# A change to a kernel

A Trainium2 kernel in raw Bass for eight cores. Each change is traced through the code before it is run; then its result is given, and at the end why.

## The inputs

From the reference program:

~~~python
kernel_name = 'mk_vit_tower_d1_tok_img256_r4_ca8fe8'
~~~

The reference program's inputs, by name, type and shape, before any split over the cores:

~~~text
x: float32 [16, 1, 224, 224]
L0_tok_W: float32 [64, 64]
L0_tok_b: float32 [64]
L0_attn_Wk: float32 [64, 64]
L0_attn_Wq: float32 [64, 64]
L0_attn_Wv: float32 [64, 64]
L0_attn_Wlr: float32 [64, 1]
L0_attn_blr: float32 [1]
L0_attn_Ws: float32 [2, 64, 64]
L0_attn_bs: float32 [2, 64]
L0_ffn_ln1_w: float32 [64]
L0_ffn_ln2_w: float32 [64]
L0_ffn_wq: float32 [64, 64]
L0_ffn_wk: float32 [32, 64]
L0_ffn_wv: float32 [32, 64]
L0_ffn_wo: float32 [64, 64]
L0_ffn_router_w: float32 [8, 64]
L0_ffn_w1: float32 [8, 170, 64]
L0_ffn_w2: float32 [8, 64, 170]
L0_ffn_w3: float32 [8, 170, 64]
~~~

## The kernel

This version passes the check below. Parts that the changes do not touch are left out, as marked.

~~~python
from contextlib import ExitStack
import numpy as np
import concourse.bass as bass
from concourse import mybir
F32 = mybir.dt.float32
F32R = mybir.dt.float32r
BF16 = mybir.dt.bfloat16
ALU = mybir.AluOpType
ACT = mybir.ActivationFunctionType
AX = mybir.AxisListType
IMAGES = 16
CORES = 8
OWN = IMAGES // CORES
# ... lines 14 to 17 left out
D = 64
# ... lines 19 to 26 left out
PAIR_W = 2 * MAIN + TAIL_W
CHUNKS = [(0, 4), (4, 7)]
HALF = IMAGES * TOK // 2
WIDE = 512
GROUP_W = [WIDE] * (HALF // WIDE) + [HALF % WIDE]
GROUPS = len(GROUP_W)
GROUP_AT = [sum(GROUP_W[:g]) for g in range(GROUPS)]
CHUNK = 128
BANK = 512
def key_chunks(qt):
    keys, n = (qt + 1) * TP, -(-(qt + 1) * TP // BANK)
# ... lines 38 to 44 left out
C_ID = 0
# ... lines 46 to 59 left out
C_ALL = C_RANK + NT * NE
F_TOK, F_KV, F_W1, F_W1T, F_KT, F_COLS = 0, D, 3 * D, 4 * D, 5 * D, 7 * D
F_BTOK, F_B0, F_B1, F_BLR, F_WLR = range(F_COLS, F_COLS + 5)
F_ALL = F_COLS + 5
def shape_constants():
    c = np.zeros((128, C_ALL), np.float32)
    c[:, C_ID:C_ID + 128] = np.eye(128)
    c[:TP, C_MASK:C_MASK + TP] = np.triu(np.full((TP, TP), NEG), 1)
    for out in range(3):
        for r in range(128):
            part, d = (r % 64) // 16, r % 16
            src = (out * 2 + r // 64) * HD + d
            low = part % 2 if out < 2 else part // 2
# ... lines 73 to 99 left out
class Steps:
    def __init__(self, eng, sem):
        self.eng, self.sem, self.start, self.n, self.base = eng, sem, 0, 0, 0
    def round(self, i, per, done=0):
        self.n, self.base = done, self.start + i * per
    def link(self, ins):
        self.n += 1
        ins.then_inc(self.sem, 1)
        self.eng.wait_ge(self.sem, self.base + self.n)
def vit_block(nc, A):
    ctx = ExitStack()
    with ctx:
# ... lines 112 to 115 left out
        con = sb("con", [128, C_ALL])
# ... lines 117 to 121 left out
        ident = con[:, C_ID:C_ID + 128]
# ... lines 123 to 156 left out
        st2 = sb("st2", [TP, 8, NT])
        kx = each("kx", [Q_ROWS, NKV, TOK], F32R)
        v1 = each("v1", [TP, NT, NKV, 32])
        mx = each("mx", [TP, NT, 32])
        mx2 = each("mx2", [TP, NT - 4, NH])
        wts = each("wts", [40, TOK], F32R)
        rt = sb("rt", [TP, 8, NT, NE])
        wt = sb("wt", [TP, NT, 40])
        first_room = ExitStack()
        def first(name, shape):
# ... lines 167 to 174 stand in the diff
        x1f = first("x1f", [128, HALF])
        eps_ln = first("eps_ln", [128, 1])
        hsq, logv, rs1 = [[wide(f"{n}_{k}") for k in range(2)] for n in ("hsq", "logv", "rs1")]
        error, dz2f, dsum, dz1f = [wide(n) for n in ("error", "dz2f", "dsum", "dz1f")]
        si2, t2, u2 = [wide(n) for n in ("si2", "t2", "u2")]
        alr_rows = first("alr_rows", [128, 2 * HALF // CHUNK])
        si1, t1, y1 = [[wide(f"{n}_{k}") for k in range(2)] for n in ("si1", "t1", "y1")]
        prod1, sum1 = wide("prod1"), wide("sum1")
        xs_rows = [first(f"xs_rows{k}", [128, 2 * WIDE // CHUNK, 2 * D]) for k in range(2)]
        dz_rows = first("dz_rows", [128, 2 * WIDE // CHUNK, 2 * D])
        mraw = first("mraw", [128, 2 * PAIRS * PAIR_W])
        own_mid = [first(f"own_mid{i}", rows) for i in range(OWN)]
        own_sq = [first(f"own_sq{i}", rows) for i in range(OWN)]
# ... lines 188 to 217 left out
        P = ctx.enter_context(nc.psum_tensor("P", [128, 8, BANK], F32))
        B_GRAD, B_VAR, B_Z1, B_KMV, B_Z2, B_DA, B_DZ2, B_XS = range(8)
# ... lines 220 to 223 left out
        def tok_cols(c):
            t0, t1 = CHUNKS[c]
            return slice(t0 * TP, t1 * TP)
        def width(c):
            return (CHUNKS[c][1] - CHUNKS[c][0]) * TP
        def in_turn(order, **stages):
            for name in order:
                next(stages[name], None)
            for stage in stages.values():
# ... lines 233 to 242 left out
        signals = {
            "loaded": "each of FIRST_LOADS has landed",
            "own_in": "the patch weights and this core's own patches have landed",
            **{f"patch_in{k}": f"sync: part {k} of all images' patches has landed" for k in range(PATCH_LOADS)},
            "later_loaded": "each of LATER_LOADS has landed",
            "pool_set": "Pool: one memset done (Pool's own order)",
            "first_set": "Pool: the memsets that the first stage reads are done",
            "set_done": "Pool: the remaining memsets are done",
            "dve_steps": "DVE: one step of a chain of dependent DVE instructions done",
            "bias_ps": "PE: mean of the patch bias",
            "fold_w_ps": "PE: both layers' weights folded with the key projection",
            "less0_ps": "PE: Wk with feature 0's row taken off the others",
            "centre_ready": "DVE: centred patch weights and bias",
            "fw_ready": "DVE: the folded first-pass weights",
            "masks_ready": "DVE: selection, identity and causal mask copies",
            "high_parts": "ACT: high part of weight block n (SPLIT)",
            "weights_split": "DVE: low part of weight block n (SPLIT)",
            "hc_ps": "PE: centred tokens of group g",
            "hsq_ready": "ACT: their squares",
            "var_ps": "PE: variance of each token, on every feature's row",
            "log_ready": "ACT: ln(variance + eps)",
            "rs1_ready": "ACT: 1 / standard deviation",
            "x1f_ready": "DVE: normalised tokens, over the group's patches",
            "own_ps": "PE: own image's tokens, token-major",
            "own_saved": "ACT: the same in SBUF",
            "own_var": "DVE: their variance",
            "own_rstd": "Pool: their 1 / standard deviation",
            "own_ready": "DVE: own image's normalised tokens",
# ... lines 271 to 283 stand in the diff
            "dsum_ready": "DVE: the same with the skip path's part",
            "pool_steps": "Pool: one step of layer 1's slope",
            "slope1_ready": "Pool: layer 1's slope",
            "dz1_ready": "DVE: layer 1's gradient, feature-major",
            "xs_turned": "PE: tokens (odd counts), silu of layer 1 (even counts) turned to rows",
            "xs_saved": "ACT: those rows in SBUF",
            "alr_ready": "ACT: tanh of the learning-rate logits",
            "dz_turned": "PE: a layer's gradient turned to rows",
            "dz_saved": "DVE: those rows times the learning rate",
            "grad_ps": "PE: group g added to the weight gradients",
            "gsum_ready": "DVE: gradient sums in SBUF",
            "gfold_ps": "PE: weight and bias gradients",
            "nws_ready": "DVE: updated weights and biases",
            "wz_ps": "PE: Wq times layer 1's new weights",
            "wz_pair_ready": "DVE: the same, block diagonal for two images",
            "w1_pair_ready": "DVE: layer 2's new weights, block diagonal",
            "query_ps": "PE: queries",
            "recall1_ps": "PE: layer 1's pre-activation",
            "recall_silu1": "ACT: its silu",
            "a1_ready": "DVE: layer 1's output",
            "recall2_ps": "PE: layer 2's pre-activation",
            "recall_silu2": "ACT: its silu",
            "recalled": "DVE: layer 2's output",
            "recalled_ps": "PE: the same turned to token rows",
            "qx_zero": "Pool: rows below the queries zeroed, then the normalised inputs x2",
            "smax_ps": "PE: one block of masked scores",
            "smax_read": "DVE: its row maximum",
            "max_ready": "DVE: all row maxima of an image",
            "mxt_ps": "PE: a chunk's maxima as rows",
            "mrow_act": "ACT: one head's maxima row, chunk 0",
            "mrow_dve": "DVE: one head's maxima row, chunk 1",
            "st_ps": "PE: two heads' shifted scores, keys on partitions",
            "exp_done": "ACT: their exponentials",
            "diag_done": "Pool: future keys of a diagonal block zeroed",
            "pv_ps": "PE: a piece's weighted values and sums",
            "pv_saved": "ACT: a chunk of them in SBUF",
            "den_ps": "PE: each head's sum on all its rows",
            "den_log": "ACT: ln of the sum",
            "rden_ready": "ACT: 1 / sum",
            "yn_ready": "DVE: attention output of a chunk",
            "wo_ps": "PE: output projection",
            "wo_used": "DVE: the residual sum",
            "var_post": "DVE: its mean square + eps",
            "rstd_post": "Pool: its 1 / root mean square",
            "rest_ready": "DVE: all residual terms but the experts",
            "post_steps": "DVE: one step of the chain in after()",
            "route_steps": "DVE: one step of the chain in route()",
            "xd2_ready": "DVE: the experts' input, each token twice",
            "xd2_ps": "PE: the same turned to features",
            "xmh_ready": "ACT: its high part",
            "xm_ready": "DVE: high | low parts",
            "logit_ps": "PE: router logits",
            "logit_read": "DVE: logits less their maximum",
            "exp_r": "ACT: their exponentials",
            "wt_ready": "DVE: the experts' weights by token",
            "wt_ps": "PE: the same turned to rows",
            "wth_ready": "ACT: their high part",
            "wts_ready": "DVE: high | low parts",
            "h1_ps": "PE: w1 products of a block",
            "silu_done": "ACT: their silu",
            "h3_ps": "PE: w3 products of a block",
            "hh_ready": "DVE: silu times w3 products",
            "bw_ps": "PE: a pair's routing weights on its rows",
            "bw_saved": "ACT: the same in SBUF",
            "y_ps": "PE: w2 products of a pair",
            "z_ready": "DVE: w2 products times routing weights",
            "z_added": "Pool: pairs summed so far (4 a chunk)",
            "fold_ps": "PE: both experts of each pair summed, token rows",
            "out_ready": "DVE: a chunk of the output",
            "out_sent": "sync: a chunk's DMA done",
        }
        S = {name: sem(name) for name in signals}
        in_memory = {
            "pre_steps": "DVE: one step of the chain in memory()",
            "xc_ready": "DVE: centred tokens",
# ... lines 359 to 361 left out
            "rstd_pre": "ACT: 1 / standard deviation, with and without the RMS norm's part",
            "xd_ready": "DVE: the attention's input, each token twice",
        }
        SM = [{name: sem(f"{name}_{i}") for name in in_memory} for i in range(OWN)]
        in_prepare = {
            "xd_ps": "PE: the same turned to features",
            "xh_ready": "ACT: its high part",
            "xs_ready": "DVE: high | low parts",
            "qk_ps": "PE: queries and keys of a chunk, then values",
            "rope_read": "DVE: a chunk's two products with cos and sin",
            "rope_done": "DVE: their sum",
            "qkh_ready": "ACT: its high part",
            "qkl_ready": "DVE: its low part",
            "v_high": "ACT: a key head's values, product of the high parts",
            "v_saved": "DVE: the values",
            "spread0_ps": "PE: chunk 0 of two heads' rows",
            "spread1_ps": "PE: chunk 1 of two heads' rows",
            "rows0_ready": "chunk 0 of those rows in SBUF",
            "rows1_ready": "chunk 1 of those rows in SBUF",
# ... lines 381 to 395 left out
        def spread_rows(eng, copy, i, o, c):
            dst, first, b = kx[i] if o == 2 else qx[i], 0 if o == 2 else 2 * o, spread_bank(i, o) + c
# ... lines 398 to 405 left out
        for k in range(2 * PAIRS):
            part = slice(k * PAIR_W, (k + 1) * PAIR_W)
# ... lines 408 to 415 left out
        def _(sp):
            for dst, src in FIRST_LOADS:
                sp.dma_start(dst, src).then_inc(S["loaded"], 16)
            for k in range(PATCH_LOADS):
                a, b = load_columns(k)
                sp.dma_start(x1f[:, a:b], A["patches"][:, a:b]).then_inc(S[f"patch_in{k}"], 16)
# ... lines 422 to 432 left out
        def _(pool):
# ... lines 434 to 452 left out
            def slope1(g):
                w, k = GROUP_W[g], g % 2
                pool.wait_ge(S["t1_ready"], g + 1)
                nc.gpsimd.tensor_tensor(prod1[:, 0:w], t1[k][:, 0:w], si1[k][:, 0:w],
                                        ALU.mult).then_inc(S["pool_steps"], 1)
                nc.gpsimd.tensor_tensor(sum1[:, 0:w], t1[k][:, 0:w], si1[k][:, 0:w],
                                        ALU.add).then_inc(S["pool_steps"], 1)
                pool.wait_ge(S["pool_steps"], 2 * g + 2)
                nc.gpsimd.tensor_tensor(y1[k][:, 0:w], sum1[:, 0:w], prod1[:, 0:w],
                                        ALU.subtract).then_inc(S["slope1_ready"], 1)
# ... lines 463 to 473 left out
            def prepare(i):
                if i:
# ... lines 476 to 480 left out
                    for k in range(OWN):
                        scale = st[k][:, 3, :].unsqueeze(2).broadcast_to(rows)
                        nc.gpsimd.tensor_tensor(x2[k][:], xc[k][:], scale, ALU.mult).then_inc(S["qx_zero"], 1)
# ... lines 484 to 489 left out
            def scores(i):
                for n, (kb, q0, q1) in enumerate(PIECES):
# ... lines 492 to 512 left out
            def experts(j):
                for n in range(27):
                    if n % 3 == 2 and n > 2:
# ... lines 516 to 526 left out
                        ins = nc.gpsimd.tensor_tensor(zacc[:, cols], before, zz[:, g % 2, 0:w], ALU.add)
                        ins.then_inc(S["z_added"], 2 if p == 1 else 1)
# ... lines 529 to 532 left out
        def _(pe):
            mm = nc.tensor.matmul
            def transposes(src, rows, b, ready):
                for c, (t0, t1) in enumerate(CHUNKS):
                    for t in range(t0, t1):
                        last = nc.tensor.transpose(P[0:rows, b + c, (t - t0) * TP:(t - t0 + 1) * TP],
                                                   src(t), ident[0:TP, 0:TP])
# ... lines 540 to 542 left out
            mm(P[:, 4, 0:1], con[:, C_MEAN:C_MEAN + 128], fraw[:, F_BTOK:F_BTOK + 1],
               start=True, stop=True).then_inc(S["bias_ps"], 1)
            for l in range(2):
                last = mm(P[:, 5, l * D:(l + 1) * D], fraw[0:D, F_KT:F_KT + 2 * D], ws[0:D, l, 0:D], start=True, stop=True)
            last.then_inc(S["fold_w_ps"], 1)
            mm(P[0:D, 6, 0:D], con[0:D, C_LESS0:C_LESS0 + D], fraw[0:D, F_KV:F_KV + D],
               start=True, stop=True).then_inc(S["less0_ps"], 1)
            def tiled(b, lhs, rhs, ready):
                for t in range(NT):
                    last = mm(P[0:TP, b, t * D:(t + 1) * D], lhs(t), rhs, start=True, stop=True)
# ... lines 553 to 558 left out
            def product(bank, weights, moving, g, first=True, last=True):
                return mm(P[:, bank, 0:GROUP_W[g]], weights, moving, start=first, stop=last)
            def centred(g):
# ... lines 562 to 564 left out
                if g >= 4:
                    pe.wait_ge(S["x1f_ready"], g - 3)
                product(g % 4, w_tok, x1f[:, cols_of(g)], g).then_inc(S["hc_ps"], 1)
            def variances(g):
                pe.wait_ge(S["hsq_ready"], g + 1)
                if OWN_FROM + 2 <= g < OWN_FROM + 2 + OWN:
                    pe.wait_ge(S["own_saved"], g - OWN_FROM - 1)
                if g >= 4:
                    pe.wait_ge(S["log_ready"], g - 3)
                product(4 + g % 4, con[:, C_MEAN:C_MEAN + 128], hsq[g % 2][:, 0:GROUP_W[g]], g).then_inc(S["var_ps"], 1)
            pe.wait_ge(S["centre_ready"], 1)
            centred(0)
            for g in range(GROUPS):
                if g + 1 < GROUPS:
                    centred(g + 1)
                if g == 0:
                    pe.wait_ge(S["fw_ready"], 1)
# ... lines 582 to 587 stand in the diff
                                               src[:, j * CHUNK:(j + 1) * CHUNK], ident)
                last.then_inc(S[turned_back], 1)
            def gradient(g):
                pe.wait_ge(S["dz_saved"], 2 * g + 2)
                pe.wait_ge(S["xs_saved"], 2 * g + 2)
                n = 2 * GROUP_W[g] // CHUNK
                for t in range(n):
                    last = mm(P[:, B_GRAD, 0:2 * D], xs_rows[g % 2][:, t, :], dz_rows[:, t, :],
                              start=g == 0 and t == 0, stop=g == GROUPS - 1 and t == n - 1)
                last.then_inc(S["grad_ps"], 1)
            def x1_to_rows(g):
                x = x1f[:, cols_of(g)]
                for j in range(GROUP_W[g] // CHUNK):
                    last = mm(P[:, B_XS, j * CHUNK:(j + 1) * CHUNK], x[:, j * CHUNK:(j + 1) * CHUNK], w_turn,
                              start=True, stop=True)
# ... lines 603 to 652 stand in the diff
                    pe.wait_ge(S["xs_saved"], 2 * g + 1)
                    to_rows(si1[g % 2], g, B_XS, "xs_turned")
            pe.wait_ge(S["gsum_ready"], 1)
            mm(P[:, B_DA, 0:D], wk_less0[0:D, :], gsum[0:D, 0:D], start=True, stop=True)
            mm(P[:, B_DA + 1, 0:D], wk_less0[:], gsum[:, D:2 * D], start=True, stop=True)
            for l in range(2):
                for half in range(2):
                    last = mm(P[half * D:(half + 1) * D, B_DZ1, l:l + 1], gsum[0:1, l * D:(l + 1) * D], ident[0:1, 0:1],
                              start=True, stop=True)
            last.then_inc(S["gfold_ps"], 1)
            pe.wait_ge(S["later_loaded"], 16 * len(LATER_LOADS))
            for c in range(2):
                mm(P[:, QUERY_BANK[c], 0:width(c)], wq_pair[:], xt[:, tok_cols(c)], start=True,
                   stop=True).then_inc(S["query_ps"], 1)
            pe.wait_ge(S["nws_ready"], 1)
            mm(P[:, 0, 0:D], wq_t[:], nws[0:D, 0, 0:D], start=True, stop=True).then_inc(S["wz_ps"], 1)
            weights_split = S["weights_split"]
            def recall():
                pe.wait_ge(S["wz_pair_ready"], 1)
                for c in range(2):
                    mm(P[:, 4 + c, 0:width(c)], wz_pair[:], xt[:, tok_cols(c)], start=True, stop=True).then_inc(S["recall1_ps"], 1)
                pe.wait_ge(S["w1_pair_ready"], 1)
                for c in range(2):
                    pe.wait_ge(S["a1_ready"], c + 1)
                    mm(P[:, 6 + c, 0:width(c)], w1_pair[:], recall_t[:, tok_cols(c)], start=True,
                       stop=True).then_inc(S["recall2_ps"], 1)
                for c, (t0, t1) in enumerate(CHUNKS):
                    pe.wait_ge(S["recalled"], c + 1)
                    for t in range(t0, t1):
                        last = nc.tensor.transpose(P[0:TP, 4 + c, (t - t0) * 128:(t - t0 + 1) * 128],
                                                   recall_t[:, t * TP:(t + 1) * TP], ident)
# ... lines 684 to 689 left out
            def prepare(i):
# ... lines 691 to 697 left out
                for c in range(2):
                    pe.wait_ge(S["xs_ready"], c + 1)
                    for k in range(2):
                        for w in (wah, wal):
                            last = mm(P[0:QK, qk_bank(i, c) + k, 0:width(c)], w[:, k * QK:(k + 1) * QK],
# ... lines 703 to 706 left out
                for t in range(NT):
                    last = mm(P[0:TP, b + 2, t * 2 * NV:(t + 1) * 2 * NV], xs[i][:, t * TP:(t + 1) * TP], wv[:],
# ... lines 709 to 711 left out
                for o in range(3):
                    for c in range(2):
# ... lines 714 to 720 left out
                        bank = spread_bank(i, o) + c
                        mm(P[:, bank, 0:width(c)], sel[0:QK, o, :], qkh[i][:, tok_cols(c)], start=True, stop=False)
                        mm(P[:, bank, 0:width(c)], sel[0:QK, 3 + o, :], qkl[i][:, tok_cols(c)], start=False,
                           stop=True).then_inc(S[f"spread{c}_ps"], 1)
                    yield
            def maxima(i):
# ... lines 727 to 731 left out
                for qt in range(NT):
                    for h in range(NH):
                        for k0, k1 in key_chunks(qt):
# ... lines 735 to 739 left out
                            last = mm(flat[0:TP, o + k0:o + k0 + wide], qx[i][:, h, qt * TP:(qt + 1) * TP],
                                      kx[i][:, h // 2, k0:k0 + wide], start=True, stop=diag >= k1)
                            if diag < k1:
                                last = mm(flat[0:TP, o + diag:o + k1], idb[:],
# ... lines 744 to 758 left out
            def scores(i):
                if i:
                    pe.wait_ge(S["exp_done"], 22)
                def weights(n):
                    kb, q0, q1 = PIECES[n]
                    for hp in range(2):
                        m = 2 * n + hp
                        if n == 0:
                            pe.wait_ge(S["mrow_act"], 4 * i + 2 * hp + 2)
                            pe.wait_ge(S["mrow_dve"], 4 * i + 2 * hp + 2)
                        if m >= 2:
                            pe.wait_ge(S["exp_done"], 22 * i + m - 1)
                        for j in range(2):
                            first_q = min(q0, q1 - LEAST)
                            last = mm(P[0:TP, (m % 2) * 2 + j, 0:q1 - first_q], kx[i][:, hp, kb * TP:(kb + 1) * TP],
                                      qx[i][:, 2 * hp + j, first_q:q1], start=True, stop=True)
                        last.then_inc(S["st_ps"], 1)
                def values(n):
# ... lines 777 to 827 left out
            def experts(j):
                def up(n):
                    c, p, k = n // 12, n // 3 % 4, n % 3
                    m = TAIL_W if k == 2 else MAIN
                    for b, ready, freed in ((2, "h1_ps", "silu_done"), (4, "h3_ps", "hh_ready")):
# ... lines 833 to 845 left out
                        for w in (wmh, wml):
                            last = mm(P[0:m, b + n % 2, 0:width(c)], w[:, o:o + m], xm[j][:, tok_cols(c)],
                                      start=(w is wmh), stop=(w is wml))
                        last.then_inc(S[ready], 1)
                def down(g):
# ... lines 851 to 857 left out
                    mm(P[:, 7, 0:w], selp[:, p, :], wts[j][:, tok_cols(c)], start=True,
# ... lines 859 to 864 left out
                    for e in range(2):
                        mm(P[64 * e:64 * e + 64, 6, 0:w], w2[:, 3 * p + e, :], hh[:, g % 2, e, 0:w], start=True,
                           stop=False)
                    for e in range(2):
                        last = mm(P[64 * e:64 * e + 64, 6, 0:w], w2[64 * e:64 * e + TAIL, 3 * p + 2, :],
# ... lines 870 to 877 left out
            def finish(j):
                for c, (t0, t1) in enumerate(CHUNKS):
# ... lines 880 to 885 left out
                    for t in range(t0, t1):
                        last = mm(fold_out(end, c, t - t0), zacc[:, t * TP:(t + 1) * TP],
                                  con[:, C_FOLD:C_FOLD + 64], start=True, stop=not end)
                    if end:
                        pe.wait_ge(S["z_ready"], 8 * OWN)
                        for t in range(t1 - t0):
                            last = mm(fold_out(end, c, t), zz[:, 1, t * TP:(t + 1) * TP],
                                      con[:, C_FOLD:C_FOLD + 64], start=False, stop=True)
# ... lines 894 to 897 left out
        def _(act):
# ... lines 899 to 907 left out
            def curve(dst, bank, func, bias, scale, w):
                return nc.scalar.activation(dst[:, 0:w], P[:, bank, 0:w], func, bias=bias, scale=scale)
            def rows_saved(dst, first, w, n, skip=0):
# ... lines 911 to 913 left out
                copy(dst[:, 0:m, first + skip:first + D], src[:, :, skip:]).then_inc(S["xs_saved"], 1)
            def squares(g):
                act.wait_ge(S["hc_ps"], g + 1)
                curve(hsq[g % 2], g % 4, ACT.Square, bias_tok[:], 1.0, GROUP_W[g]).then_inc(S["hsq_ready"], 1)
# ... lines 918 to 923 left out
            b_0, b_1 = fraw[:, F_B0:F_B0 + 1], fraw[:, F_B1:F_B1 + 1]
            squares(0)
            for g in range(GROUPS):
                w = GROUP_W[g]
                if g + 1 < GROUPS:
                    squares(g + 1)
                act.wait_ge(S["var_ps"], g + 1)
                if g >= 2:
                    act.wait_ge(S["x1f_ready"], g - 1)
                curve(logv[g % 2], 4 + g % 4, ACT.Ln, eps_ln[:], 1.0, w).then_inc(S["log_ready"], 1)
                act.wait_ge(S["log_ready"], g + 1)
                nc.scalar.activation(rs1[g % 2][:, 0:w], logv[g % 2][:, 0:w], ACT.Exp, scale=-0.5).then_inc(S["rs1_ready"], 1)
# ... lines 936 to 950 stand in the diff
                logits = P[:, B_XS, 0:w].rearrange("p (t f) -> p t f", f=D)[:, :, 0]
                nc.scalar.activation(alr_rows[:, t:t + 2 * w // CHUNK], logits, ACT.Tanh, bias=half_bias[:, 2:3],
                                     scale=0.5).then_inc(S["alr_ready"], 1)
                rows_saved(xs_rows[k], 0, w, 2 * g + 1, skip=1)
                if 1 <= g <= len(SPLIT):
                    high_part(g - 1)
# ... lines 957 to 962 stand in the diff
                    for c in range(2):
                        act.wait_ge(S[given], c + 1)
                        nc.scalar.activation(silu_t[:, tok_cols(c)], P[:, bank + c, 0:width(c)], ACT.Silu,
                                             bias=nws[:, layer, D:D + 1]).then_inc(S[done], 1)
                yield
            def memory(i):
                S = SM[i]
                if not i:
                    nc.scalar.preload_act_table_set("natural_log_exp_and_others")
                act.wait_ge(S["xc_ready"], 1)
# ... lines 973 to 998 left out
            def shift(i):
                act.wait_ge(S["mxt_ps"], 2 * i + 1)
                for h in range(NH):
                    nc.scalar.activation(qx[i][64:96, h, tok_cols(0)], P[64:96, SHIFT_BANK[i], 0:width(0)], ACT.Copy,
                                         scale=con[64:96, C_MAXROW + h:C_MAXROW + h + 1]
                                         ).then_inc(S["mrow_act"], 1)
                yield
            def scores(i):
                for n, (kb, q0, q1) in enumerate(PIECES):
# ... lines 1008 to 1046 left out
            def experts(j):
                for n in range(26):
                    if n < 24:
# ... lines 1050 to 1054 left out
                        nc.scalar.activation(su[0:r, n % 2, 0:w], P[0:r, 2 + n % 2, 0:w],
                                             ACT.Silu).then_inc(S["silu_done"], 1)
# ... lines 1057 to 1066 left out
        def _(dve):
# ... lines 1068 to 1071 left out
                return s.unsqueeze(2).broadcast_to([TP, NT, n])
            def variance(src, centre, var, link, st, sq, xc=None):
                if centre:
                    link(V.reduce_sum(st[:, 0, :], src, axis=AX.X))
                    link(V.scalar_tensor_tensor(xc, over_tiles(st[:, 0, :]), -1.0 / D, src, ALU.mult, ALU.add))
                    src = xc
                link(V.tensor_tensor(sq, src, src, ALU.mult))
                link(V.reduce_sum(st[:, 5, :], sq, axis=AX.X))
                V.tensor_scalar(st[:, 2, :], st[:, 5, :], 1.0 / D, EPS_LN if centre else EPS_RMS, ALU.mult,
                                ALU.add).then_inc(var, 1)
            dve.wait_ge(S["loaded"], 16 * len(FIRST_LOADS))
# ... lines 1083 to 1108 stand in the diff
            def low_part(n):
                raw, high, low, ln = SPLIT[n]
                dve.wait_ge(S["high_parts"], n + 1)
                V.scalar_tensor_tensor(low, raw, lnw[:, ln:ln + 1], high.bitcast(F32), ALU.mult,
                                       ALU.subtract).then_inc(S["weights_split"], 1)
            step2 = Steps(dve, S["step2"])
            for g in range(GROUPS):
                if g in OWN_AT:
                    i = OWN_AT.index(g)
                    dve.wait_ge(S["own_saved"], i + 1)
                    variance(h_of[i], True, S["own_var"], link, st[i], own_sq[i][:], own_mid[i][:])
                dve.wait_ge(S["rs1_ready"], g + 1)
                V.scalar_tensor_tensor(x1f[:, cols_of(g)], P[:, g % 4, 0:GROUP_W[g]], bias_tok[:],
                                       rs1[g % 2][:, 0:GROUP_W[g]], ALU.add, ALU.mult).then_inc(S["x1f_ready"], 1)
            for i in range(OWN):
                dve.wait_ge(S["own_rstd"], i + 1)
                V.tensor_tensor(x1_of[i], own_mid[i][:], over_tiles(st[i][:, 3, :]), ALU.mult).then_inc(S["own_ready"], 1)
            dve.wait_ge(S["later_loaded"], 16 * len(LATER_LOADS))
            dve.wait_ge(S["set_done"], 1)
            V.tensor_copy(sel[:], con[:, C_SELH:C_SELH + 768].rearrange("p (o r) -> p o r", o=6))
            V.tensor_copy(selp[:], con[0:40, C_PAIR:C_PAIR + PAIRS * 128].rearrange("p (o r) -> p o r", o=PAIRS))
            V.tensor_copy(idb[:], con[0:TP, C_ID:C_ID + TP])
            V.tensor_copy(maskb[:], con[0:TP, C_MASK:C_MASK + TP]).then_inc(S["masks_ready"], 1)
            def before_first(g):
                w = GROUP_W[g]
                dve.wait_ge(S["da_ps"], g + 1)
                V.tensor_tensor(dsum[:, 0:w], P[:, B_DA, 0:w], error[:, 0:w], ALU.add).then_inc(S["dsum_ready"], 1)
                dve.wait_ge(S["slope1_ready"], g + 1)
                dve.wait_ge(S["dsum_ready"], g + 1)
                V.scalar_tensor_tensor(dz1f[:, 0:w], y1[g % 2][:, 0:w], 1.0, dsum[:, 0:w], ALU.add,
                                       ALU.mult).then_inc(S["dz1_ready"], 1)
            def weighted_rows(g, bank, first, n):
                dve.wait_ge(S["dz_turned"], n)
                dve.wait_ge(S["alr_ready"], g + 1)
                if g >= 1:
                    dve.wait_ge(S["grad_ps"], g)
                m, t = 2 * GROUP_W[g] // CHUNK, 2 * GROUP_AT[g] // CHUNK
                src = P[:, bank, 0:GROUP_W[g]].rearrange("p (t f) -> p t f", f=D)
                rates = alr_rows[:, t:t + m].unsqueeze(2).broadcast_to([128, m, D])
                V.scalar_tensor_tensor(dz_rows[:, 0:m, first:first + D], rates, 1.0, src, ALU.add,
                                       ALU.mult).then_inc(S["dz_saved"], 1)
            for g in range(GROUPS):
                w, k = GROUP_W[g], g % 2
                if g >= 1:
# ... lines 1153 to 1172 stand in the diff
                    V.tensor_copy(xt[:, tok_cols(1)], P[:, XT_BANK + 1, 0:width(1)]).then_inc(S["xt_saved"], 1)
                if 1 <= g <= len(SPLIT):
                    low_part(g - 1)
            before_first(GROUPS - 1)
            weighted_rows(GROUPS - 1, B_DZ2, D, 2 * GROUPS - 1)
            weighted_rows(GROUPS - 1, B_DZ1, 0, 2 * GROUPS)
            link(V.tensor_scalar(nws[:], ws[:], 1.0 - LR * WD, None, ALU.mult))
            dve.wait_ge(S["grad_ps"], GROUPS)
            V.tensor_copy(gsum[:], P[:, B_GRAD, 0:2 * D]).then_inc(S["gsum_ready"], 1)
            dve.wait_ge(S["gfold_ps"], 1)
            link(V.tensor_scalar(gacc[:, :, 0:D], P[:, B_DA:B_DA + 2, 0:D], MAX_ALR / (2 * D), None, ALU.mult))
            link(V.tensor_scalar(gacc[:, :, D], P[:, B_DZ1, 0:2], MAX_ALR / (2 * D), None, ALU.mult))
            link(V.scalar_tensor_tensor(gtmp[:], gacc[:], -1.0, gacc[:], ALU.mult, ALU.max))
            link(V.tensor_scalar(gtmp[:], gtmp[:], EPS_ADAM, None, ALU.add))
            link(V.reciprocal(gtmp[:], gtmp[:]))
            link(V.scalar_tensor_tensor(gtmp[:], gacc[:], LR, gtmp[:], ALU.mult, ALU.mult))
            V.tensor_tensor(nws[:], nws[:], gtmp[:], ALU.subtract).then_inc(S["nws_ready"], 1)
            dve.wait_ge(S["wz_ps"], 1)
            for r in halves:
# ... lines 1192 to 1194 left out
            for r in halves:
# ... lines 1196 to 1198 left out
            def twice(dup, src, stats, ready, at=3):
                V.tensor_tensor(dup[:], src.unsqueeze(2).broadcast_to([TP, NT, 2, D]),
                                stats[:, at, :].unsqueeze(2).unsqueeze(3).broadcast_to([TP, NT, 2, D]),
                                ALU.mult).then_inc(ready, 1)
            def low_parts(dst, high, low, b, given, ready, i, S=S):
                r = dst.shape[0]
                for c in range(2):
                    dve.wait_ge(S[given], 2 * i + c + 1)
                    V.scalar_tensor_tensor(dst[:, tok_cols(c)], high[:, tok_cols(c)].bitcast(F32),
                                           con[0:r, low:low + 1], P[0:r, b + c, 0:width(c)], ALU.mult,
                                           ALU.add).then_inc(S[ready], 1)
            recalled_ps = S["recalled_ps"]
            pre = [Steps(dve, SM[i]["pre_steps"]) for i in range(OWN)]
            post = Steps(dve, S["post_steps"])
            router = Steps(dve, S["route_steps"])
            def recall():
                for c in range(2):
# ... lines 1216 to 1218 left out
                    V.tensor_tensor(recall_t[:, cols], silu_t[:, cols], P[:, QUERY_BANK[c], 0:width(c)],
                                    ALU.add).then_inc(S["a1_ready"], 1)
                for c in range(2):
                    cols = tok_cols(c)
                    dve.wait_ge(S["recall_silu2"], c + 1)
                    V.tensor_tensor(recall_t[:, cols], recall_t[:, cols], silu_t[:, cols], ALU.add).then_inc(S["recalled"], 1)
                yield
            def memory(i):
                S, link, stats = SM[i], pre[i].link, st[i]
                for c, (t0, t1) in enumerate(CHUNKS):
                    dve.wait_ge(recalled_ps, c + 1)
                    answer = P[0:TP, 4 + c, 0:(t1 - t0) * 128].rearrange("p (t k f) -> p t k f", k=OWN, f=D)[:, :, i, :]
                    link(V.tensor_tensor(h2[i][:, t0:t1, :], h_of[i][:, t0:t1, :], answer, ALU.add))
                link(V.reduce_sum(stats[:, 0, :], h2[i][:], axis=AX.X))
                V.scalar_tensor_tensor(xc[i][:], over_tiles(stats[:, 0, :]), -1.0 / D, h2[i][:], ALU.mult, ALU.add).then_inc(S["xc_ready"], 1)
# ... lines 1234 to 1236 left out
                V.tensor_scalar(stats[:, 1, :], stats[:, 5, :], 1.0 / D, EPS_LN, ALU.mult, ALU.add)
                V.tensor_scalar(stats[:, 2, :], stats[:, 5, :], (1.0 + EPS_RMS) / D, EPS_RMS * EPS_LN, ALU.mult,
                                ALU.add).then_inc(S["var_pre"], 1)
# ... lines 1240 to 1243 left out
            def prepare(i):
                low_parts(xs[i], xh[i], C_LOW64, 4 * i, "xh_ready", "xs_ready", 0, SP[i])
                yield
                for c in range(2):
                    cols, b = tok_cols(c), qk_bank(i, c)
                    dve.wait_ge(SP[i]["qk_ps"], c + 1)
                    V.tensor_tensor(qk[i][:, cols], P[0:QK, b, 0:width(c)], rope[:, 0, cols], ALU.mult)
                    V.tensor_tensor(qk_sin[i][:, cols], P[0:QK, b + 1, 0:width(c)], rope[:, 1, cols],
                                    ALU.mult).then_inc(SP[i]["rope_read"], 1)
                    dve.wait_ge(SP[i]["rope_read"], c + 1)
                    V.tensor_tensor(qk[i][:, cols], qk[i][:, cols], qk_sin[i][:, cols], ALU.add).then_inc(SP[i]["rope_done"], 1)
                    yield
                for c in range(2):
                    cols = tok_cols(c)
                    dve.wait_ge(SP[i]["qkh_ready"], c + 1)
                    V.tensor_tensor(qkl[i][:, cols], qk[i][:, cols], qkh[i][:, cols].bitcast(F32),
                                    ALU.subtract).then_inc(SP[i]["qkl_ready"], 1)
# ... lines 1261 to 1263 left out
                for g in range(NKV):
                    last = V.tensor_tensor(v1[i][:, :, g, 0:HD], v1[i][:, :, g, 0:HD], v[:, :, 1, g, :], ALU.add)
# ... lines 1266 to 1271 left out
            def maxima(i):
                f = 0
                for qt in range(NT):
                    for h in range(NH):
                        for k0, k1 in key_chunks(qt):
                            dve.wait_ge(S["smax_ps"], FILLS * i + f + 1)
                            o = RING[i][f % len(RING[i])] * BANK
                            part = mx2[i][:, qt - 4, h:h + 1] if k0 else mx[i][:, qt, h:h + 1]
                            V.reduce_max(part, flat[0:TP, o:o + k1 - k0], axis=AX.X).then_inc(S["smax_read"], 1)
# ... lines 1281 to 1287 left out
            def shift(i):
                dve.wait_ge(S["mxt_ps"], 2 * i + 2)
                for h in range(NH):
                    V.tensor_scalar(qx[i][64:96, h, tok_cols(1)], P[64:96, SHIFT_BANK[i] + 1, 0:width(1)],
                                    con[64:96, C_MAXROW + h:C_MAXROW + h + 1], None,
                                    ALU.mult).then_inc(S["mrow_dve"], 1)
                yield
            rank = con[0:TP, C_RANK:C_RANK + NT * NE].rearrange("p (t e) -> p t e", e=NE)
            def after(i):
# ... lines 1297 to 1299 left out
                for c in range(2):
                    dve.wait_ge(S["rden_ready"], 2 * i + c + 1)
                    V.tensor_tensor(yn[:, tok_cols(c)], pv[:, tok_cols(c)], yn[:, tok_cols(c)],
                                    ALU.mult).then_inc(S["yn_ready"], 1)
                yield
                dve.wait_ge(S["wo_ps"], i + 1)
                V.tensor_tensor(x2[i][:], x2[i][:], tiles(b), ALU.add).then_inc(S["wo_used"], 1)
# ... lines 1307 to 1309 left out
                V.tensor_tensor(h2[i][:], h2[i][:], x2[i][:], ALU.add).then_inc(S["rest_ready"], 1)
# ... lines 1311 to 1315 left out
            def route(i):
# ... lines 1317 to 1325 left out
                V.tensor_tensor(rs(0), rs(2), over_tiles(st2[:, 0, :], NE), ALU.subtract).then_inc(S["logit_read"], 1)
# ... lines 1327 to 1357 left out
            def experts(j):
                for n in range(27):
                    m = n - 1
                    if 0 <= m < 24:
# ... lines 1362 to 1368 left out
                        V.tensor_tensor(hh[0:r, g % 2, m % 3, 0:w], su[0:r, m % 2, 0:w],
                                        P[0:r, 4 + m % 2, 0:w], ALU.mult).then_inc(S["hh_ready"], 1)
                    if n % 3 == 2 and n > 2:
# ... lines 1372 to 1377 left out
                        V.tensor_tensor(zz[:, g % 2, 0:w], bw[:, g % 2, 0:w], P[:, 6, 0:w],
                                        ALU.mult).then_inc(S["z_ready"], 1)
                    yield
            def finish(j):
                for c, (t0, t1) in enumerate(CHUNKS):
# ... lines 1383 to 1385 left out
                    V.tensor_tensor(x2[j][:, t0:t1, :], h2[j][:, t0:t1, :], folded, ALU.add).then_inc(S["out_ready"], 1)
                    yield
            second_pass(recall, memory, prepare, maxima, shift, scores, after, route, spread, experts, finish)
LOAD_FROM = [0, 1, 3, 6, 9, GROUPS]
# ... lines 1390 to 1396 left out
def load_columns(k):
    first, end = LOAD_FROM[k], LOAD_FROM[k + 1]
    return GROUP_AT[first], GROUP_AT[end - 1] + GROUP_W[end - 1]
def cols_of(g):
    return slice(GROUP_AT[g], GROUP_AT[g] + GROUP_W[g])
# ... lines 1402 to 1406 left out
def lay_out(x, L0_tok_W, L0_tok_b, L0_attn_Wk, L0_attn_Wq, L0_attn_Wv, L0_attn_Wlr, L0_attn_blr, L0_attn_Ws,
# ... lines 1408 to 1411 left out
    halves = np.concatenate([patches[:, :HALF], patches[:, HALF:]], 0)
# ... lines 1413 to 1415 left out
    same = lambda a: a.reshape(-1, 1)
    fw = np.concatenate([twice(L0_tok_W.T), twice(L0_attn_Wk), twice(L0_attn_Wv), twice(L0_attn_Ws[1]),
# ... lines 1418 to 1439 left out
    con, rope = shape_constants()
# ... lines 1441 to 1465 left out
~~~

## The check

Each version is built for the chip and then run in the instruction-level simulator with its race detector on. The run must end, and the outputs must be finite and agree with the reference within bounds. A version can fail by a data race, a semaphore race, a deadlock, NaN or inf, wrong values, a read of memory that it has not written, or a refusal by the build. The simulator fills memory that was never written with NaN and refuses most reads of bytes that still belong to an earlier tile.

## Change 1, to the kernel above

~~~diff
--- before.py
+++ after.py
@@ -167,8 +167,11 @@
             return first_room.enter_context(nc.sbuf_tensor(name, shape, F32))
         wide = lambda name: first(name, [128, WIDE])
         fraw = first("fraw", [128, F_ALL])
-        fw = first("fw", [128, 7, 128])
-        w_tok, w_z1, w_kmv, w_turn, w_kw1, w_w1, w_w1t = [fw[:, k, :] for k in range(7)]
+        fw = first("fw", [128, 2, 128])
+        w_z1, w_kw1, w_kmv, w_w1t = [first(n, [128, D]) for n in ("w_z1", "w_kw1", "w_kmv", "w_w1t")]
+        w_tok, w_turn = [fw[:, k, :] for k in range(2)]
+        w_w1 = fraw[:, F_W1:F_W1 + D]
+        halves = [slice(a, a + D) for a in (0, D)]
         fmean = first("fmean", [128, 1])
         bias_tok = first("bias_tok", [128, 1])
         half_bias = first("half_bias", [128, 3])
@@ -271,13 +274,13 @@
             "xt_ps": "PE: both own images' normalised tokens, feature-major",
             "xt_saved": "ACT, then DVE: one chunk of them in SBUF",
             "z1_ps": "PE: layer 1's pre-activation",
-            "kmv_ps": "PE: keys - values",
+            "early_ps": "PE: the tokens' part of layer 2's pre-activation (odd counts), of the error (even counts)",
+            "kmv_ps": "PE: keys - values + silu of layer 1",
             "z2_ps": "PE: layer 2's pre-activation",
             "si1_ready": "ACT: silu of layer 1",
             "t1_ready": "ACT: tanh for layer 1's slope",
-            "si2_ready": "ACT: silu of layer 2",
             "t2_ready": "ACT: tanh for layer 2's slope",
-            "kmv_used": "DVE: keys - values read",
+            "kmv_used": "DVE: the whole error, in SBUF",
             "step2": "DVE: one step of layer 2's error and slope",
             "dz2_ready": "DVE: layer 2's gradient, feature-major",
             "da_ps": "PE: the gradient handed to layer 1's output",
@@ -582,6 +585,14 @@
                 variances(g)
                 if OWN_FROM <= g < OWN_FROM + OWN:
                     own_tokens(g - OWN_FROM)
+            def same_half(bank, weights, moving, g, first, last):
+                for r in halves:
+                    ins = mm(P[r, bank, 0:GROUP_W[g]], weights(r), moving[r, :], start=first, stop=last)
+                return ins
+            def other_half(bank, weights, moving, g, first, last):
+                for k, r in enumerate(halves):
+                    ins = mm(P[halves[1 - k], bank, 0:GROUP_W[g]], weights[r, :], moving[r, :], start=first, stop=last)
+                return ins
             def to_rows(src, g, bank, turned_back):
                 for j in range(GROUP_W[g] // CHUNK):
                     last = nc.tensor.transpose(P[:, bank, j * CHUNK:(j + 1) * CHUNK],
@@ -603,50 +614,54 @@
                 last.then_inc(S["xs_turned"], 1)
             pe.wait_ge(S["set_done"], 1)
             pe.wait_ge(S["x1f_ready"], GROUPS - 2)
-            product(B_Z1, w_z1, x1f[:, cols_of(0)], 0).then_inc(S["z1_ps"], 1)
+            other_half(B_Z1, w_z1, x1f[:, cols_of(0)], 0, True, True).then_inc(S["z1_ps"], 1)
             for g in range(GROUPS + 1):
                 if g < GROUPS:
-                    x = x1f[:, cols_of(g)]
+                    x, s1 = x1f[:, cols_of(g)], si1[g % 2][:, 0:GROUP_W[g]]
                     if g >= 1:
                         pe.wait_ge(S["t2_ready"], g)
-                    if g == 0:
+                    else:
                         pe.wait_ge(S["log_ready"], GROUPS)
-                    product(B_Z2, w_kw1, x, g, last=False)
-                    if g == 0:
-                        pe.wait_ge(S["x1f_ready"], GROUPS)
                 if g >= 1:
                     pe.wait_ge(S["dz2_ready"], g)
                     if g == 1:
                         pe.wait_ge(S["xt_saved"], 2)
                     if g >= 2:
                         pe.wait_ge(S["dsum_ready"], g - 1)
-                    product(B_DA, w_w1t, dz2f[:, 0:GROUP_W[g - 1]], g - 1).then_inc(S["da_ps"], 1)
+                if g < GROUPS:
+                    other_half(B_Z2, w_kw1, x, g, True, False).then_inc(S["early_ps"], 1)
+                if g >= 1:
+                    same_half(B_DA, lambda r: w_w1t[r, :], dz2f[:, 0:GROUP_W[g - 1]], g - 1, True,
+                              True).then_inc(S["da_ps"], 1)
                     if g >= 2:
                         pe.wait_ge(S["dz_saved"], 2 * g - 3)
                     to_rows(dz2f, g - 1, B_DZ2, "dz_turned")
                 if g < GROUPS:
                     if g == 0:
-                        product(B_KMV, w_kmv, x, g).then_inc(S["kmv_ps"], 1)
+                        pe.wait_ge(S["x1f_ready"], GROUPS)
+                    else:
+                        pe.wait_ge(S["kmv_used"], g)
                     pe.wait_ge(S["si1_ready"], g + 1)
-                    product(B_Z2, w_w1, si1[g % 2][:, 0:GROUP_W[g]], g, first=False).then_inc(S["z2_ps"], 1)
+                    other_half(B_KMV, w_kmv, x, g, True, False).then_inc(S["early_ps"], 1)
+                    pe.wait_ge(S["early_ps"], 2 * g + 1)
+                    same_half(B_Z2, lambda r: w_w1[r, :], s1, g, False, True).then_inc(S["z2_ps"], 1)
                     if g >= 1:
-                        pe.wait_ge(S["kmv_used"], g)
-                        product(B_KMV, w_kmv, x, g).then_inc(S["kmv_ps"], 1)
+                        pe.wait_ge(S["xs_saved"], 2 * g)
+                    x1_to_rows(g)
                 if g >= 1:
                     pe.wait_ge(S["dz1_ready"], g)
                     if g >= 2:
                         pe.wait_ge(S["dz_saved"], 2 * g - 2)
                     to_rows(dz1f, g - 1, B_DZ1, "dz_turned")
-                if g < GROUPS:
-                    if g >= 1:
-                        pe.wait_ge(S["xs_saved"], 2 * g)
-                    x1_to_rows(g)
                 if g == 0:
                     pe.wait_ge(S["own_ready"], OWN)
                     transposes(lambda t: x1_pair[:, t, :, :].rearrange("p i f -> p (i f)"), 128, XT_BANK, S["xt_ps"])
                 if g + 1 < GROUPS:
                     pe.wait_ge(S["t1_ready"], g + 1)
-                    product(B_Z1, w_z1, x1f[:, cols_of(g + 1)], g + 1).then_inc(S["z1_ps"], 1)
+                    other_half(B_Z1, w_z1, x1f[:, cols_of(g + 1)], g + 1, True, True).then_inc(S["z1_ps"], 1)
+                if g < GROUPS:
+                    pe.wait_ge(S["early_ps"], 2 * g + 2)
+                    same_half(B_KMV, lambda r: ident[r, r], s1, g, False, True).then_inc(S["kmv_ps"], 1)
                 if g >= 1:
                     gradient(g - 1)
                 if g < GROUPS:
@@ -936,15 +951,18 @@
                 if OWN_FROM <= g < OWN_FROM + OWN:
                     own_saved(g - OWN_FROM)
             act.wait_ge(S["set_done"], 1)
-            for g in range(GROUPS):
+            def layer1(g):
                 w, k = GROUP_W[g], g % 2
                 act.wait_ge(S["z1_ps"], g + 1)
                 if g >= 2:
                     act.wait_ge(S["slope1_ready"], g - 1)
                 curve(si1[k], B_Z1, ACT.Silu, b_0, 1.0, w).then_inc(S["si1_ready"], 1)
                 curve(t1[k], B_Z1, ACT.Tanh, half_bias[:, 0:1], 0.5, w).then_inc(S["t1_ready"], 1)
+            layer1(0)
+            for g in range(GROUPS):
+                w, k = GROUP_W[g], g % 2
                 act.wait_ge(S["z2_ps"], g + 1)
-                curve(si2, B_Z2, ACT.Silu, b_1, 1.0, w).then_inc(S["si2_ready"], 1)
+                curve(si2, B_Z2, ACT.Silu, b_1, 1.0, w)
                 curve(t2, B_Z2, ACT.Tanh, half_bias[:, 1:2], 0.5, w).then_inc(S["t2_ready"], 1)
                 act.wait_ge(S["xs_turned"], 2 * g + 1)
                 t = 2 * GROUP_AT[g] // CHUNK
@@ -957,6 +975,8 @@
                 if g == 0:
                     act.wait_ge(S["xt_ps"], 1)
                     copy(xt[:, tok_cols(0)], P[:, XT_BANK, 0:width(0)]).then_inc(S["xt_saved"], 1)
+                if g + 1 < GROUPS:
+                    layer1(g + 1)
                 rows_saved(xs_rows[k], D, w, 2 * g + 2)
             def recall():
                 for layer, (bank, given, done) in enumerate(((4, "recall1_ps", "recall_silu1"), (6, "recall2_ps", "recall_silu2"))):
@@ -1083,26 +1103,23 @@
             dve.wait_ge(S["first_set"], 1)
             link(V.reduce_sum(fmean[:], fraw[:, F_TOK:F_TOK + D], axis=AX.X))
             link(V.tensor_scalar(fmean[:], fmean[:], -1.0 / D, None, ALU.mult))
-            halves = [slice(a, a + D) for a in (0, D)]
             for r in halves:
                 V.tensor_scalar(w_tok[r, r], fraw[r, F_TOK:F_TOK + D], fmean[r, :], None, ALU.add)
             dve.wait_ge(S["bias_ps"], 1)
             V.tensor_tensor(bias_tok[:], fraw[:, F_BTOK:F_BTOK + 1], P[:, 4, 0:1], ALU.subtract).then_inc(S["centre_ready"], 1)
             dve.wait_ge(S["fold_w_ps"], 1)
-            for r in halves:
-                V.tensor_copy(w_z1[r, r], P[r, 5, 0:D])
-                V.tensor_copy(w_kw1[r, r], P[r, 5, D:2 * D])
+            V.tensor_copy(w_z1[:], P[:, 5, 0:D])
+            V.tensor_copy(w_kw1[:], P[:, 5, D:2 * D])
             dve.wait_ge(S["less0_ps"], 1)
             for half in range(2):
                 last = V.tensor_copy(wk_less0[0:D, half * D:(half + 1) * D], P[0:D, 6, 0:D])
             last.then_inc(S["fw_ready"], 1)
             for n, r in enumerate(halves):
-                a = n * D
-                V.tensor_tensor(w_kmv[r, r], fraw[r, F_KV:F_KV + D], fraw[r, F_KV + D:F_KV + 2 * D], ALU.subtract)
-                V.tensor_copy(w_turn[r, a + 1:a + D], con[r, C_ID + a + 1:C_ID + a + D])
-                V.tensor_copy(w_turn[r, a:a + 1], fraw[r, F_WLR:F_WLR + 1])
-                V.tensor_copy(w_w1[r, r], fraw[r, F_W1:F_W1 + D])
-                V.tensor_scalar(w_w1t[r, r], fraw[r, F_W1T:F_W1T + D], 0.5, None, ALU.mult)
+                a, o = n * D, (1 - n) * D
+                V.tensor_copy(w_turn[r, o + 1:o + D], con[r, C_ID + a + 1:C_ID + a + D])
+                V.tensor_copy(w_turn[r, o:o + 1], fraw[r, F_WLR:F_WLR + 1])
+            V.tensor_tensor(w_kmv[:], fraw[:, F_KV:F_KV + D], fraw[:, F_KV + D:F_KV + 2 * D], ALU.subtract)
+            V.tensor_scalar(w_w1t[:], fraw[:, F_W1T:F_W1T + D], 0.5, None, ALU.mult)
             V.tensor_scalar(half_bias[:], fraw[:, F_B0:F_B0 + 3], 0.5, None, ALU.mult)
             for half in range(2):
                 V.tensor_copy(wk_less0[D:2 * D, half * D:(half + 1) * D], con[D:2 * D, C_ID + D:C_ID + 2 * D])
@@ -1153,20 +1170,18 @@
                     before_first(g - 1)
                     weighted_rows(g - 1, B_DZ2, D, 2 * g - 1)
                     weighted_rows(g - 1, B_DZ1, 0, 2 * g)
-                dve.wait_ge(S["si1_ready"], g + 1)
-                dve.wait_ge(S["kmv_ps"], g + 1)
-                V.tensor_tensor(error[:, 0:w], P[:, B_KMV, 0:w], si1[k][:, 0:w], ALU.add).then_inc(S["kmv_used"], 1)
                 dve.wait_ge(S["t2_ready"], g + 1)
                 V.scalar_tensor_tensor(u2[:, 0:w], t2[:, 0:w], -1.0, si2[:, 0:w], ALU.add,
                                        ALU.mult).then_inc(S["step2"], 1)
-                dve.wait_ge(S["kmv_used"], g + 1)
-                V.tensor_tensor(error[:, 0:w], error[:, 0:w], si2[:, 0:w], ALU.add).then_inc(S["step2"], 1)
-                step2.n += 2
-                dve.wait_ge(S["step2"], step2.n - 1)
+                step2.n += 1
+                dve.wait_ge(S["step2"], step2.n)
                 V.scalar_tensor_tensor(u2[:, 0:w], t2[:, 0:w], 1.0, u2[:, 0:w], ALU.add,
                                        ALU.subtract).then_inc(S["step2"], 1)
+                dve.wait_ge(S["kmv_ps"], g + 1)
+                V.tensor_tensor(error[:, 0:w], P[:, B_KMV, 0:w], si2[:, 0:w], ALU.add).then_inc(S["kmv_used"], 1)
                 step2.n += 1
                 dve.wait_ge(S["step2"], step2.n)
+                dve.wait_ge(S["kmv_used"], g + 1)
                 V.tensor_tensor(dz2f[:, 0:w], u2[:, 0:w], error[:, 0:w], ALU.mult).then_inc(S["dz2_ready"], 1)
                 if g == 0:
                     dve.wait_ge(S["xt_ps"], 2)
~~~

### Trace

1. The hunks in the diff's order.
   - Buffers: `fw` shrinks from 7 planes to 2. `w_z1`, `w_kw1`, `w_kmv`, `w_w1t` become [128, 64], `w_w1` becomes a slice of `fraw`, and `halves` moves up.
   - Signals: `si2_ready` goes, `early_ps` arrives, and `kmv_ps` and `kmv_used` change meaning.
   - PE: `same_half` and `other_half` are added, and the order over B_Z1=2, B_KMV=3, B_Z2=4, B_DA=5, B_XS=7 is rewritten. B_KMV gets silu of layer 1 through `ident`.
   - ACT: `layer1(g+1)` now runs inside iteration g.
   - DVE setup: dense weight copies, with `w_turn` crossing halves.
   - DVE loop: one sum for the error, and `step2` advances by 2 a group.

2. Do the swapped halves stay consistent? `other_half` takes rows 0:64 to outputs 64:128, then rows 64:128 to outputs 0:64.
   - z1 is therefore swapped, and so are `si1` and `t1`.
   - Z2 gets x crossed (swapped) plus `same_half` of swapped s1, which agree. KMV gets x crossed plus s1 straight, which agree.
   - dz2, DA through `w_w1t`, and dz1 all stay swapped.
   - The row forms of dz and `si1` come from plain transposes, hence swapped. `w_turn[r, o + 1:o + D]` with `o = (1 - n) * D` crosses x, and `w_turn[r, o:o + 1]` crosses the learning-rate logits with it.
   - The gradient sums over all row blocks, so a common swap does not change it. The weights and biases are read in both halves in the old code too. Values agree.

3. Who writes the new operands?
   - `w_z1[:]` and `w_kw1[:]` copy `P[:, 5, ...]`; the fold matmul has 2*D = 128 stationary columns, so all 128 partitions exist.
   - `w_kmv[:]` and `w_w1t[:]` are written whole from `fraw`.
   - `w_w1` is loaded data in `fraw`, of which PE already read the bias column for the bias matmul. `ident[r, r]` are 64x64 identity blocks.
   - `w_turn`'s other blocks need zeros. The Pool memset of `fw` is in left-out lines, and nothing printed contradicts it.
   - PE waits for `x1f_ready` >= GROUPS - 2, an increment behind every one of these copies on DVE. The Trainium skill says that queue is strict FIFO.

4. Are the half-array matmuls legal? K=64 and M=64 start at partitions 0 or 64, and the skill's TensorE page lets tile positions be 32-multiples. Widths reach 512 fp32, one bank. The two of a pair come from different row tiles but write different quadrants. The skill's PSUM page measured the collision for different row tiles on one bank × quadrant; it also quotes a stricter vendor sentence that names the bank. The passing `down` writes `P[64 * e:64 * e + 64, 6, ...]` from `w2[64 * e:...]`, the same diagonal shape in one bank. Some residual risk stays with the crossed pair.

5. Do crossed and straight writes meet in one quadrant? Early Z2 writes 64:128 from rows 0:64, then the straight one writes it from rows 64:128. `pe.wait_ge(S["early_ps"], 2 * g + 1)` stands between.
   - `early_ps` rises twice a group: Z2 early gives 2g+1, KMV early 2g+2. For g=0 these are 1 and 2; g=6, 13 and 14; the last group index G-1, 2G-1 and 2G.
   - The `ident` matmul waits for 2g+2. Each increment sits on the pair's second matmul, and matmuls complete in program order, so the first is covered.
   - Across groups, Z2 early(g) waits for `t2_ready` g and KMV early(g) for `kmv_used` g. B_Z1 always uses crossed tiles and B_DA straight ones. Closed.

6. Are accumulation flags right? Each half starts with `True`, clearing only its own two quadrants of its bank. The later straight pair has `start=False` and adds. No other `start` touches banks 3 or 4 in between.

7. Are banks free at first use? `centred` uses bank g%4. B_Z1=2 keeps the former `x1f_ready` wait, GROUPS-2. KMV early(0) follows `pe.wait_ge(S["x1f_ready"], GROUPS)`, so bank 3 is read out. Z2, XS and the rest of 4..7 follow `log_ready` GROUPS. XT_BANK is not printed, but `xt_saved` 2 still precedes all bank writes of g=1.

8. Is `si1` overwritten early, since `layer1` moved forward? `layer1(g+1)` writes the slot of g-1. Pool's reader is closed by `slope1_ready` >= g. PE's readers are Z2(g-1), `ident`(g-1) and `to_rows`(g-1), all issued before Z1(g+1), whose `z1_ps` g+2 is awaited. `t1` is covered the same way. Z1(g+1) overwrites bank 2 after `t1_ready` g+1, so both ACT reads are over.

9. `si2` and `t2` have one buffer. ACT writes for g after `z2_ps` g+1. PE issued that after `dz2_ready` g, which follows both `step2` waits and `kmv_used`, so all DVE readers of g-1 are finished. DVE reads `si2` after `t2_ready`; silu precedes tanh on ACT's FIFO.

10. DVE counts: group 0 has `step2` 1, wait 1, then u2 gives 2, wait 2. Group 5 waits at 11 and 12. `error` for g is written after `before_first(g-1)` waited for `dsum_ready` g. `dz2f` is overwritten after `dz_turned` 2g-1, which covers both PE readers. The sum's only PSUM input is bank 3.

11. Is there a cycle?
   - g=0: PE needs `si1_ready` 1 (ACT has it from `layer1(0)`), gives z2, x rows, XT, Z1(1), kmv. ACT gives t2, xs 1, its `xt` copy, then waits `z1_ps` 2, which precedes PE's wait for xs 1. It then saves xs 2 after `to_rows`.
   - g=6: PE waits t2 6, dz2 6, `kmv_used` 6, `si1_ready` 7 from ACT iteration 5, xs 12, dz1 6, `t1_ready` 7. All come from iteration 5 or from da of this trip. DVE's `dz_saved` 12 needs `dz_turned` 12, issued before `gradient(5)`.
   - Last: ACT skips `layer1(GROUPS)`, PE skips Z1. At g=GROUPS only DA, transposes and gradient remain, fed by `dz2_ready` GROUPS. It closes.

12. `xs_rows[k]`: the ACT write for g follows `xs_turned` 2g+1. PE issued that after `gradient(g-2)` of iteration g-1, completed in order. Moving `x1_to_rows` before the dz1 transposes does not cross that, and `xs_saved` 2g still guards bank 7.

13. Space falls (3584 to 2048 bytes a partition). Second-pass placement is in left-out lines. `fraw` was already live through the loop by `b_0` and `b_1`.

14. No fault was found. The riskiest new access is the straight matmul adding into quadrants written from the other row tile; the two `early_ps` waits close it. The forecast is a pass, with doubt left for the crossed pair in one bank and the unseen memset.

Verdict before the run: it passes the check (chance of passing: 86 in 100).

### Result

The version passed the check. It also gave the right result on a Trainium2 chip.

## Why change 1 passed

A near version failed with a data race:

~~~text
PsumBankConflict: PSUM bank conflict (core 0): PE WRITE(P) and the earlier PE WRITE(P) both use PSUM bank 4, partitions 0-31, and nothing orders them: the earlier instruction is PE instruction #48 and engine PE is only synchronized with PE instructions through #46. PSUM collision: two Tensor Engine matmuls from different row tiles (stationary operands at SBUF partitions 64 and 0, tiling mode 64x64) write the same PSUM bank quadrant (partitions 0-63 and 0-63) without ordering. The PE array runs different row tiles of one tiling mode concurrently; on trn2 this is NRT error 1004 (PSUM_COLLISION) at 4 or more fp32 columns per matmul and silently wrong sums at 1-2 columns.
[cut]
~~~

From that version to this one (the hunks that bear on the fault; one other is left out):

~~~diff
--- before.py
+++ after.py
@@ -275,9 +275,9 @@
             "xt_saved": "ACT, then DVE: one chunk of them in SBUF",
             "z1_ps": "PE: layer 1's pre-activation",
+            "early_ps": "PE: the tokens' part of layer 2's pre-activation (odd counts), of the error (even counts)",
             "kmv_ps": "PE: keys - values + silu of layer 1",
             "z2_ps": "PE: layer 2's pre-activation",
             "si1_ready": "ACT: silu of layer 1",
             "t1_ready": "ACT: tanh for layer 1's slope",
-            "si2_ready": "ACT: silu of layer 2",
             "t2_ready": "ACT: tanh for layer 2's slope",
             "kmv_used": "DVE: the whole error, in SBUF",
@@ -630,5 +630,5 @@
                         pe.wait_ge(S["dsum_ready"], g - 1)
                 if g < GROUPS:
-                    other_half(B_Z2, w_kw1, x, g, True, False)
+                    other_half(B_Z2, w_kw1, x, g, True, False).then_inc(S["early_ps"], 1)
                 if g >= 1:
                     same_half(B_DA, lambda r: w_w1t[r, :], dz2f[:, 0:GROUP_W[g - 1]], g - 1, True,
@@ -643,5 +643,6 @@
                         pe.wait_ge(S["kmv_used"], g)
                     pe.wait_ge(S["si1_ready"], g + 1)
-                    other_half(B_KMV, w_kmv, x, g, True, False)
+                    other_half(B_KMV, w_kmv, x, g, True, False).then_inc(S["early_ps"], 1)
+                    pe.wait_ge(S["early_ps"], 2 * g + 1)
                     same_half(B_Z2, lambda r: w_w1[r, :], s1, g, False, True).then_inc(S["z2_ps"], 1)
                     if g >= 1:
@@ -660,4 +661,5 @@
                     other_half(B_Z1, w_z1, x1f[:, cols_of(g + 1)], g + 1, True, True).then_inc(S["z1_ps"], 1)
                 if g < GROUPS:
+                    pe.wait_ge(S["early_ps"], 2 * g + 2)
                     same_half(B_KMV, lambda r: ident[r, r], s1, g, False, True).then_inc(S["kmv_ps"], 1)
                 if g >= 1:
~~~

The place most open to breakage is bank 4 (`B_Z2`), where layer 2's pre-activation is summed from two tile layouts. `other_half` writes partitions 0-63 from stationary rows 64-127. `same_half` then adds to the same partitions from rows 0-63.

TensorE issue order does not protect different row tiles. The rule is in the message, and the skill's PSUM page agrees: two row tiles of one tiling mode writing one bank × quadrant collide.

Here the crossed pair carries `.then_inc(S["early_ps"], 1)`, and `pe.wait_ge(S["early_ps"], 2 * g + 1)` precedes the straight pair. In bank 3, `pe.wait_ge(S["early_ps"], 2 * g + 2)` does the same before the `ident` matmuls.

The near version lacked these lines. Its message names bank 4, stationary partitions 64 and 0, and PE ordered only through #46 while the earlier write is #48. The pair is likely the second matmul of `other_half(B_Z2, ...)` and the first of `same_half(B_Z2, ...)` at g = 0. Its `si1_ready` wait reaches back only to the `B_Z1` product, likely #46. The same gap in bank 3 was not reported; that bank alone without its wait is not run.

The trace in hindsight. Step 5 decided it: the counts 2g+1 and 2g+2, recounted as 1 and 2 at g = 0 and 13 and 14 at g = 6, order both layout changes, and `t2_ready` and `kmv_used` cover the next group. 

Step 3 assumed the `fw` memset. Step 6's "No other `start` touches banks 3 or 4 in between" rested on unprinted `XT_BANK` and `B_DZ1`, since transposes to them run between the two KMV parts. Step 7 admits the first gap; step 13 leaves placement unseen.

The pass settles these doubts for this kernel. The chip run's right result also supports step 4's crossed pair, with different row tiles in different quadrants of one bank. The near version's message confirms the hazard that step 5 closes.

To carry over. When one full-array matmul accumulation is split into half-array tiles, check every bank × quadrant that receives writes from different row tiles of one tiling mode for a completion wait or an explicit drain between them, because TensorE issue order is not enough there.
